# Peeling the first turn of the routed-expert pipeline loops on four engines, and of the closing add loop on VectorE

A Trainium2 kernel in raw Bass, reviewed for correctness before it was run.

## The reference

~~~python
import numpy as np
import jax
import jax.numpy as jnp
def _softmax(x, axis=-1):
    return jax.nn.softmax(x, axis=axis)
def _gelu(x):
    return jax.nn.gelu(x, approximate=True)
def _silu(x):
    return jax.nn.silu(x)
def _sigmoid(x):
    return jax.nn.sigmoid(x)
def _layernorm(x, axis=-1, eps=1e-05):
    m = jnp.mean(x, axis=axis, keepdims=True)
    v = jnp.var(x, axis=axis, keepdims=True)
    return (x - m) / jnp.sqrt(v + eps)
def _scatter_add(tgt, idx, src, axis=0):
    return tgt.at[idx].add(src)
def _segment_sum(src, seg, n):
    return jax.ops.segment_sum(src, seg, n)
kernel_name = 'mk_prb_d1_jaxref_r8_3d9be5'
def setup_inputs(seed: int=0):
    np.random.seed(seed)
    _w = jnp.asarray
    def _L0_attn_setup():
        import jax, jax.numpy as jnp
        import numpy as np
        HEADS = 16
        key = jax.random.key(seed)
        k1, k2, k3, k4 = jax.random.split(key, 4)
        C, T, E = (8, 512, 128)
        D = E // HEADS
        x = jax.random.normal(k1, (C, T, E), dtype=jnp.float32)
        Wq = jax.random.normal(k2, (D, D), dtype=jnp.float32) * (1.0 / np.sqrt(D))
        Wk = jax.random.normal(k3, (D, D), dtype=jnp.float32) * (1.0 / np.sqrt(D))
        Wv = jax.random.normal(k4, (D, D), dtype=jnp.float32) * (1.0 / np.sqrt(D))
        return {'x': x, 'Wq': Wq, 'Wk': Wk, 'Wv': Wv}
    _L0_attn_in = _L0_attn_setup()
    def _L0_ffn_setup():
        import jax, jax.numpy as jnp
        import numpy as np
        DIM = 128
        INTER = 176
        N_EXPERTS = 16
        TOPK = 2
        N_SHARED = 2
        SHARED_INTER = N_SHARED * INTER
        ROUTE_SCALE = 1.0
        key = jax.random.key(seed)
        ks = jax.random.split(key, 16)
        s = 0.02
        return {'x': jax.random.normal(ks[0], (2, 256, DIM), dtype=jnp.float32), 'gate_w': jax.random.normal(ks[1], (DIM, N_EXPERTS), dtype=jnp.float32) * s, 'gate_b': jnp.zeros((N_EXPERTS,), dtype=jnp.float32), 'w1': jax.random.normal(ks[2], (N_EXPERTS, DIM, INTER), dtype=jnp.float32) * s, 'b1': jnp.zeros((N_EXPERTS, INTER), dtype=jnp.float32), 'w3': jax.random.normal(ks[3], (N_EXPERTS, DIM, INTER), dtype=jnp.float32) * s, 'b3': jnp.zeros((N_EXPERTS, INTER), dtype=jnp.float32), 'w2': jax.random.normal(ks[4], (N_EXPERTS, INTER, DIM), dtype=jnp.float32) * s, 'b2': jnp.zeros((N_EXPERTS, DIM), dtype=jnp.float32), 'sw1': jax.random.normal(ks[5], (DIM, SHARED_INTER), dtype=jnp.float32) * s, 'sb1': jax.random.normal(ks[6], (SHARED_INTER,), dtype=jnp.float32) * s, 'sw3': jax.random.normal(ks[7], (DIM, SHARED_INTER), dtype=jnp.float32) * s, 'sb3': jax.random.normal(ks[8], (SHARED_INTER,), dtype=jnp.float32) * s, 'sw2': jax.random.normal(ks[9], (SHARED_INTER, DIM), dtype=jnp.float32) * s, 'sb2': jax.random.normal(ks[10], (DIM,), dtype=jnp.float32) * s}
    _L0_ffn_in = _L0_ffn_setup()
    _d = {'L0_attn_x': _L0_attn_in['x'], 'L0_attn_Wq': _L0_attn_in['Wq'], 'L0_attn_Wk': _L0_attn_in['Wk'], 'L0_attn_Wv': _L0_attn_in['Wv'], 'L0_ffn_gate_w': _L0_ffn_in['gate_w'], 'L0_ffn_gate_b': _L0_ffn_in['gate_b'], 'L0_ffn_w1': _L0_ffn_in['w1'], 'L0_ffn_b1': _L0_ffn_in['b1'], 'L0_ffn_w3': _L0_ffn_in['w3'], 'L0_ffn_b3': _L0_ffn_in['b3'], 'L0_ffn_w2': _L0_ffn_in['w2'], 'L0_ffn_b2': _L0_ffn_in['b2'], 'L0_ffn_sw1': _L0_ffn_in['sw1'], 'L0_ffn_sb1': _L0_ffn_in['sb1'], 'L0_ffn_sw3': _L0_ffn_in['sw3'], 'L0_ffn_sb3': _L0_ffn_in['sb3'], 'L0_ffn_sw2': _L0_ffn_in['sw2'], 'L0_ffn_sb2': _L0_ffn_in['sb2']}
    _x0 = _d['L0_attn_x']
    _d['L0_attn_x'] = jax.random.normal(jax.random.fold_in(jax.random.key(seed), 1), (16, 256, 128), dtype=_x0.dtype)
    del _x0
    return _d
def reference(L0_attn_x, L0_attn_Wq, L0_attn_Wk, L0_attn_Wv, L0_ffn_gate_w, L0_ffn_gate_b, L0_ffn_w1, L0_ffn_b1, L0_ffn_w3, L0_ffn_b3, L0_ffn_w2, L0_ffn_b2, L0_ffn_sw1, L0_ffn_sb1, L0_ffn_sw3, L0_ffn_sb3, L0_ffn_sw2, L0_ffn_sb2):
    def _L0_attn_ref(x, Wq, Wk, Wv):
        import jax, jax.numpy as jnp
        import numpy as np
        HEADS = 16
        C, T, E = x.shape
        H = HEADS
        D = E // H
        xr = x.reshape(C, T, H, D)
        q = jnp.einsum('cthd,ed->cthe', xr, Wq)
        k = jnp.einsum('cthd,ed->cthe', xr, Wk)
        v = jnp.einsum('cthd,ed->cthe', xr, Wv)
        diag_scores = jnp.einsum('cthd,cthd->cth', q, k) / jnp.sqrt(jnp.asarray(E, x.dtype))
        probs = jax.nn.softmax(diag_scores, axis=0)
        vsum = v.sum(axis=1)
        attn = probs[..., None] * vsum[:, None, :, :]
        return attn.reshape(C, T, E)
    def _L0_ffn_ref(x, gate_w, gate_b, w1, b1, w3, b3, w2, b2, sw1, sb1, sw3, sb3, sw2, sb2):
        import jax, jax.numpy as jnp
        import numpy as np
        DIM = 128
        INTER = 176
        N_EXPERTS = 16
        TOPK = 2
        N_SHARED = 2
        SHARED_INTER = N_SHARED * INTER
        ROUTE_SCALE = 1.0
        shape = x.shape
        xf = x.reshape(-1, DIM)
        logits = xf @ gate_w + gate_b
        scores = jax.nn.softmax(logits.astype(jnp.float32), axis=-1)
        top_vals, top_idx = jax.lax.top_k(scores, TOPK)
        weights = (top_vals * ROUTE_SCALE).astype(x.dtype)
        cw = (jax.nn.one_hot(top_idx, N_EXPERTS, dtype=x.dtype) * weights[..., None]).sum(axis=1)
        h = jnp.einsum('td,edh->teh', xf, w1) + b1
        g = jnp.einsum('td,edh->teh', xf, w3) + b3
        a = jax.nn.silu(h) * g
        y = jnp.einsum('teh,ehd,te->td', a, w2, cw) + cw @ b2
        z = jax.nn.silu(xf @ sw1 + sb1) * (xf @ sw3 + sb3) @ sw2 + sb2
        return (y + z).reshape(shape)
    x = L0_attn_x
    xn = _layernorm(x, axis=-1)
    x = x + _L0_attn_ref(xn, L0_attn_Wq, L0_attn_Wk, L0_attn_Wv) + _L0_ffn_ref(xn, L0_ffn_gate_w, L0_ffn_gate_b, L0_ffn_w1, L0_ffn_b1, L0_ffn_w3, L0_ffn_b3, L0_ffn_w2, L0_ffn_b2, L0_ffn_sw1, L0_ffn_sb1, L0_ffn_sw3, L0_ffn_sb3, L0_ffn_sw2, L0_ffn_sb2)
    return x
_drawn_inputs = setup_inputs
def setup_inputs(seed=0):
    import zlib
    import numpy as np
    out = dict(_drawn_inputs(seed))
    spreads = {'L0_ffn_gate_b': (0.0, 0.8),
     'L0_ffn_b1': (0.0, 0.8),
     'L0_ffn_b3': (0.0, 0.8),
     'L0_ffn_b2': (0.0, 0.8)}
    factors = {'L0_ffn_gate_w': 7.468,
     'L0_ffn_w1': 8.0,
     'L0_ffn_w3': 8.0,
     'L0_ffn_w2': 8.0,
     'L0_ffn_sw1': 8.0,
     'L0_ffn_sb1': 8.0,
     'L0_ffn_sw3': 8.0,
     'L0_ffn_sb3': 8.0,
     'L0_ffn_sw2': 8.0,
     'L0_ffn_sb2': 18.143}
    for name, (base, spread) in spreads.items():
        noise = np.random.default_rng([zlib.crc32(name.encode()), seed]).standard_normal(out[name].shape)
        drawn = base * np.exp(spread * noise) if base else spread * noise
        out[name] = jnp.asarray(drawn.astype(out[name].dtype))
    for name, factor in factors.items():
        out[name] = (out[name] * factor).astype(out[name].dtype)
    return out
~~~

## The kernel before

This version passed the check below.

~~~python
import concourse.bass as bass
from concourse import mybir
from contextlib import ExitStack
ALU = mybir.AluOpType
ACT = mybir.ActivationFunctionType
AX = mybir.AxisListType
F32 = mybir.dt.float32
BF16 = mybir.dt.bfloat16
I32 = mybir.dt.int32
U32 = mybir.dt.uint32
P = 128
C, T = 16, 256
N = C * T
NT = N // P
GT = 4
NG = NT // GT
GW = GT * P
H, D = 16, 8
NE, F = 16, 176
FH = F // 2
F2 = 2 * F
SF = 352
SCH = [(0, 128), (128, 128), (256, 96)]
NB = len(SCH)
NS = 80
UN = 8
ROW = P + 2
EPS = 1e-5
BIG = 3.0e38
NBIAS = NE * (F2 + P)
K_ID, K_BLK, K_U, K_ONE = 0, 128, 256, 384
K_BO = 512
K_REV = K_BO + H
K_TILE = K_REV + NE
K_TOK = K_TILE + NS
K_PAD = K_TOK + NT
K_EPS = K_PAD + NS
KW = K_EPS + 2
NY = 2 * N + NS * P
class Chain:
    def __init__(self, eng, sem):
        self.eng, self.sem, self.base, self.n = eng, sem, 0, 0
    def did(self, ins):
        ins.then_inc(self.sem, 1)
        self.n += 1
    def sync(self, ins=None):
        if ins is not None:
            self.did(ins)
        self.eng.wait_ge(self.sem, self.base + self.n)
    def turn(self, start, it, per):
        self.base, self.n = start + it * per, 0
    def after(self, total):
        self.base, self.n = 0, total
def build(nc, d):
    ctx = ExitStack()
    with ctx:
        def sb(name, shape, dt=F32):
            return ctx.enter_context(nc.sbuf_tensor(name, shape, dt))
        def sem(name):
            return ctx.enter_context(nc.semaphore(name))
        xslot = nc.dram_tensor("xslot", (NS * P, ROW), F32).ap()
        ydram = nc.dram_tensor("ydram", (NY, P), F32).ap()
        bdram = nc.dram_tensor("bdram", (3, NBIAS), BF16).ap()
        kc = sb("kc", [P, KW])
        ubf = sb("ubf", [P, P], BF16)
        obf = sb("obf", [P, P], BF16)
        X = sb("X", [P, NT, P])
        XR = sb("XR", [P, NT, ROW])
        xnT = sb("xnT", [P, N])
        xns = sb("xns", [P, 2, GT, P])
        xTs = sb("xTs", [P, 2, GW])
        prod = sb("prod", [P, 2, GW])
        st = sb("st", [P, NT, 6])
        mv = sb("mv", [P, 3, NT])
        rstd = sb("rstd", [P, NT])
        xsum = sb("xsum", [P, C])
        wqk = sb("wqk", [P, 3, P])
        wbd = sb("wbd", [P, 3, P])
        mbd = sb("mbd", [P, P])
        gw = sb("gw", [P, NE])
        gb = sb("gb", [P, NE])
        sb2 = sb("sb2", [P, P])
        sw1 = sb("sw1", [P, SF])
        sw3 = sb("sw3", [P, SF])
        sw2 = sb("sw2", [P, NB, P])
        sbc = sb("sbc", [P, NB, 2])
        fw = sb("fw", [P, NS * ROW])
        fill = fw[:, :].rearrange("p (s r) -> p s r", r=ROW)
        w13 = fw[:, 0:NE * F2]
        w2 = fw[0:FH, NE * F2:NE * (F2 + 2 * P)]
        braw = sb("braw", [P, NBIAS // P])
        bres = sb("bres", [P, NBIAS // P])
        bprt = sb("bprt", [P, 3, NBIAS // P], BF16)
        bsp = sb("bsp", [3, NBIAS], BF16)
        Vb = sb("Vb", [P, C, P])
        lg = sb("lg", [P, NT, NE])
        ex = sb("ex", [P, NT, NE])
        sd = sb("sd", [P, C, 2 * H])
        pr = sb("pr", [P, C, 2 * H])
        at = sb("at", [P, 2, 2, P])
        eq = sb("eq", [P, NT, NE])
        lg2 = sb("lg2", [P, NT, NE])
        m1 = sb("m1", [P, NT, NE])
        m2 = sb("m2", [P, NT, NE])
        mbf = sb("mbf", [P, NT, NE], BF16)
        tj = sb("tj", [P, NE, NT])
        gj = sb("gj", [P, NE, NT])
        one = sb("one", [P, NE * NT])
        slot = sb("slot", [P, NT, NE])
        sm = sb("sm", [P, 8, NT])
        se = sb("se", [P, 8, NE])
        ntl = sb("ntl", [P, NE], I32)
        idx = sb("idx", [P, 2, NT], I32)
        ecmp = sb("ecmp", [1, NS, NE])
        emf = sb("emf", [1, NS])
        emi = sb("emi", [1, NS], I32)
        sS = sb("sS", [P, 2, NB, GW])
        sG = sb("sG", [P, 2, NB, GW])
        Qv = sG[:].rearrange("p b c w -> p (b c w)")[:, 0:C * P].rearrange("p (c e) -> p c e", c=C)
        yl = sS[:].rearrange("p b c w -> p (b c w)")[:, 0:4 * GW].rearrange("p (b k w) -> p b k w", b=2, k=2)
        ob = sS[:].rearrange("p b c w -> p (b c w)")[:, 4 * GW:6 * GW].rearrange("p (b w) -> p b w", b=2)
        RX = sb("RX", [P, UN, ROW])
        meta = sb("meta", [P, UN, 2])
        xTs_w = xTs[:].rearrange("p b w -> p (b w)")
        rxT = xTs_w[:, 0:2 * P].rearrange("p (b w) -> p b w", b=2)
        sg = xTs_w[:, 2 * P:2 * P + 2 * F].rearrange("p (b w) -> p b w", b=2)
        ra = xTs_w[:, 2 * P + 2 * F:2 * P + 4 * F].rearrange("p (b w) -> p b w", b=2)
        raT = sb("raT", [FH, 2, 2 * P])
        yb = sb("yb", [P, UN, P])
        PS = ctx.enter_context(nc.psum_tensor("PS", [P, 8, 512], F32))
        MX, MX2, R1, R2, SUM, CW1, CW2 = range(7)
        NEX, TLF, PIN, BAS, OFF = range(5)
        ident = kc[:, K_ID:K_ID + P]
        rev_b = kc[:, K_REV:K_REV + NE].rearrange("p (a e) -> p a e", a=1).to_broadcast([P, NT, NE])
        def over_e(col):
            return col.rearrange("p (t a) -> p t a", a=1).to_broadcast([P, NT, NE])
        l_x = [sem(f"l_x{g}") for g in range(NG)]
        x_in = sem("x_in")
        l_kc, l_ws, l_sh, l_w13, l_w2, l_b = (sem(n) for n in ("l_kc", "l_ws", "l_sh", "l_w13", "l_w2", "l_b"))
        cd, ca, cp = sem("cd"), sem("ca"), sem("cp")
        k_bf, k_wbd, k_mbd, k_bprt = sem("k_bf"), sem("k_wbd"), sem("k_mbd"), sem("k_bprt")
        d_bst, d_bld, d_fill = sem("d_bst"), sem("d_bld"), sem("d_fill")
        s_var, s_std, s_xn, s_xr, s_tp, s_xt, s_xc = (sem(n) for n in ("s_var", "s_std", "s_xn", "s_xr", "s_tp", "s_xt", "s_xc"))
        s_y, s_pr, s_sc = sem("s_y"), sem("s_pr"), sem("s_sc")
        s_lg, s_dl, s_ds, s_exg, s_exa, s_q, s_v, s_vb = (sem(n) for n in ("s_lg", "s_dl", "s_ds", "s_exg", "s_exa", "s_q", "s_v", "s_vb"))
        s_m, s_rk, s_em, s_idx, s_cw = (sem(n) for n in ("s_m", "s_rk", "s_em", "s_idx", "s_cw"))
        s_up, s_sg, s_sm, s_z, s_za = (sem(n) for n in ("s_up", "s_sg", "s_sm", "s_z", "s_za"))
        s_at, s_ax, s_x2 = sem("s_at"), sem("s_ax"), sem("s_x2")
        d_sc = [sem("d_sc0"), sem("d_sc1")]
        d_rx = [sem(f"d_rx{u}") for u in range(UN)]
        d_y = [sem(f"d_y{u}") for u in range(UN)]
        r_meta, r_tp, r_xt, r_up, r_sg, r_a, r_at, r_att, r_dn, r_y = (
            sem(n) for n in ("r_meta", "r_tp", "r_xt", "r_up", "r_sg", "r_a", "r_at", "r_att", "r_dn", "r_y"))
        d_yl = [sem("d_yl0"), sem("d_yl1")]
        d_o = [sem("d_o0"), sem("d_o1")]
        p_gate = sem("p_gate")
        s_f1, s_f2 = sem("s_f1"), sem("s_f2")
        x_v = d["x"].rearrange("(t p) e -> p t e", p=P)
        out_v = d["out"].rearrange("(t p) e -> p t e", p=P)
        y_v = ydram[0:2 * N, :].rearrange("(k t p) e -> k p t e", k=2, p=P)
        xs_v = xslot.rearrange("(s p) r -> s p r", p=P)
        def j_turn(j, u, ahead):
            return loop_it[0] + (u + ahead) // UN
        loop_it = [None]
        def steps(eng, run, chain=None, per=0):
            turns = (NS - 4) // UN
            for j in range(-1, 3):
                run(j, j, True)
            start = chain.n if chain else 0
            with eng.Fori(0, turns) as it:
                loop_it[0] = it
                if chain:
                    chain.turn(start, it, per)
                for u in range(3, 3 + UN):
                    run(it * UN + u, u, False)
            if chain:
                chain.after(start + turns * per)
            for j in range(3 + turns * UN, NS + 4):
                run(j, j, True)
        def has(j, fixed):
            return not fixed or 0 <= j < NS
        block = ctx.enter_context(nc.Block())
        @block.sync
        def _(sp):
            sp.dma_start(kc[:], d["kc"]).then_inc(l_kc, 16)
            for g in range(NG):
                sp.dma_start(X[:, g * GT:(g + 1) * GT, :], x_v[:, g * GT:(g + 1) * GT, :]).then_inc(l_x[g], 16)
                if g == 0:
                    sp.dma_start(wqk[:].rearrange("p a b -> p (a b)"), d["wqk"]).then_inc(l_ws, 16)
                    sp.dma_start(gw[:], d["gate_w"]).then_inc(l_ws, 16)
                    sp.dma_start(gb[:], d["gate_b"].to_broadcast([P, NE])).then_inc(l_ws, 16)
                    sp.dma_start(sb2[:], d["sb2"].to_broadcast([P, P])).then_inc(l_ws, 16)
                    sp.dma_start(braw[:], d["biases"]).then_inc(l_b, 16)
            sp.dma_start(sw1[:], d["sw1"]).then_inc(l_sh, 16)
            sp.dma_start(sw3[:], d["sw3"]).then_inc(l_sh, 16)
            sp.dma_start(sw2[:, 0:2, :], d["sw2"][0:256, :].rearrange("(c p) n -> p c n", p=P)).then_inc(l_sh, 16)
            sp.dma_start(sw2[0:96, 2, :], d["sw2"][256:SF, :]).then_inc(l_sh, 16)
            sp.dma_start(sbc[:, 0:2, :], d["sb_a"]).then_inc(l_sh, 16)
            sp.dma_start(sbc[0:96, 2:3, :], d["sb_b"]).then_inc(l_sh, 16)
            for g in range(NG):
                sp.wait_ge(l_x[g], 16)
                sp.sem_inc(x_in, 1)
            sp.wait_ge(d_fill, 16)
            sp.dma_start(w13, d["w13"]).then_inc(l_w13, 16)
            sp.dma_start(w2, d["w2"]).then_inc(l_w2, 16)
            sp.wait_ge(k_bprt, 1)
            for k in range(3):
                sp.dma_start(bdram[k].rearrange("(p w) -> p w", p=P), bprt[:, k, :]).then_inc(d_bst, 16)
            sp.wait_ge(d_bst, 48)
            sp.dma_start(bsp[:], bdram).then_inc(d_bld, 16)
            sp.wait_ge(d_sc[0], 16 * NT)
            sp.wait_ge(d_sc[1], 16 * NT)
            def load(j, u, turn):
                if turn is not None:
                    sp.wait_ge(r_tp, j - UN + 1)
                    sp.wait_ge(r_meta, j - UN + 1)
                sp.dma_start(RX[:, u, :], xs_v[j]).then_inc(d_rx[u], 16)
            for u in range(UN):
                load(u, u, None)
            with sp.Fori(0, NS // UN - 1) as it:
                for u in range(UN):
                    load((it + 1) * UN + u, u, it)
            for u in range(UN):
                sp.wait_ge(d_y[u], 16 * (NS // UN))
            def fetch(g, b, first):
                if not first:
                    sp.wait_ge(s_f2, g - 1)
                sp.dma_start(yl[:, b, 0, :].rearrange("p (t e) -> p t e", t=GT),
                             y_v[0][:, bass.ds(g * GT, GT), :]).then_inc(d_yl[b], 16)
                sp.dma_start(yl[:, b, 1, :].rearrange("p (t e) -> p t e", t=GT),
                             y_v[1][:, bass.ds(g * GT, GT), :]).then_inc(d_yl[b], 16)
            fetch(0, 0, True)
            fetch(1, 1, True)
            with sp.Fori(0, NG // 2 - 1) as it:
                for b in range(2):
                    fetch(it * 2 + 2 + b, b, False)
            for b in range(2):
                sp.wait_ge(d_o[b], 16 * (NG // 2))
        @block.gpsimd
        def _(pool):
            ch = Chain(pool, cp)
            def gate():
                pool.sem_inc(p_gate, 1)
            pool.memset(one[:], 1.0)
            ch.did(pool.memset(fw[:, :], 0.0))
            pool.wait_ge(l_kc, 16)
            ch.sync()
            ch.did(pool.tensor_copy(fill[:, :, P:P + 1].bitcast(I32),
                                    kc[:, K_PAD:K_PAD + NS].bitcast(I32).rearrange("p (s a) -> p s a", a=1)))
            ch.did(pool.tensor_copy(XR[:, :, P:P + 1].bitcast(I32),
                                    kc[:, K_TOK:K_TOK + NT].bitcast(I32).rearrange("p (s a) -> p s a", a=1)))
            ch.sync()
            pool.dma_start(xslot.rearrange("(p s) r -> p (s r)", p=P),
                           fw[:, :]).then_inc(d_fill, 16)
            with pool.Fori(0, NG // 2) as it:
                for b in range(2):
                    g = it * 2 + b
                    pool.wait_ge(s_xn, g + 1)
                    pool.tensor_copy(XR[:, bass.ds(g * GT, GT), 0:P], xns[:, b]).then_inc(s_xr, 1)
                    pool.wait_ge(s_xt, 2 * g + 2)
                    pool.tensor_copy(xnT[:, bass.ds(g * GW, GW)], xTs[:, b]).then_inc(s_xc, 1)
            pool.tensor_tensor(Qv, xsum[:].rearrange("p (c a) -> p c a", a=1).to_broadcast([P, C, P]),
                               wbd[:, 2:3, :].to_broadcast([P, C, P]), ALU.mult).then_inc(s_q, 1)
            pool.tensor_tensor(X[:], X[:], sb2[:].rearrange("p (a e) -> p a e", a=1).to_broadcast([P, NT, P]),
                               ALU.add).then_inc(s_x2, 1)
            pool.wait_ge(d_fill, 16)
            pool.wait_ge(s_idx, 2)
            for k in range(2):
                pool.wait_ge(s_cw, k + 1)
                for t in range(NT):
                    pool.indirect_dma_start(xslot, bass.IndirectOffsetOnAxis(ap=idx[:, k, t:t + 1], axis=0),
                                            XR[:, t, :], None).then_inc(d_sc[k], 16)
            def run(j, u, fixed):
                if has(j + 1, fixed):
                    v = (u + 1) % UN
                    turn = (j + 1) // UN if fixed else None
                    pool.wait_ge(d_rx[v], 16 * (turn + 1) if fixed else j_turn(j, u, 1) * 16 + 16)
                    pool.wait_ge(d_y[v], 16 * turn if fixed else j_turn(j, u, 1) * 16)
                    gate()
                    pool.tensor_copy(meta[:, v, :], RX[:, v, P:ROW]).then_inc(r_meta, 1)
                if has(j - 3, fixed):
                    v = (u - 3) % UN
                    pool.wait_ge(r_y, j - 2)
                    pool.wait_ge(r_meta, j - 2)
                    gate()
                    pool.indirect_dma_start(ydram, bass.IndirectOffsetOnAxis(ap=meta[:, v, 0:1].bitcast(I32), axis=0),
                                            yb[:, v, :], None).then_inc(d_y[v], 16)
            steps(pool, run)
            with pool.Fori(0, NG // 2) as it:
                for b in range(2):
                    g = it * 2 + b
                    pool.wait_ge(d_yl[b], it * 32 + 32)
                    pool.tensor_tensor(yl[:, b, 0, :], yl[:, b, 0, :], yl[:, b, 1, :], ALU.add).then_inc(s_f1, 1)
        @block.vector
        def _(dve):
            ch = Chain(dve, cd)
            dve.wait_ge(l_kc, 16)
            dve.tensor_copy(ubf[:], kc[:, K_U:K_U + P])
            dve.tensor_copy(obf[:], kc[:, K_ONE:K_ONE + P]).then_inc(k_bf, 1)
            with dve.Fori(0, NG) as g:
                dve.wait_ge(x_in, g + 1)
                for t in range(GT):
                    ins = dve.bn_stats(st[:, bass.ds(g * GT + t, 1), :].rearrange("p a s -> p (a s)"),
                                       X[:, bass.ds(g * GT + t, 1), :].rearrange("p a s -> p (a s)"))
                ch.turn(0, g, 1)
                ch.did(ins)
            ch.after(NG)
            ch.sync()
            me, mo, ve, vo = (st[:, :, k] for k in (1, 4, 2, 5))
            mean, var, dm = mv[:, 0, :], mv[:, 1, :], mv[:, 2, :]
            ch.did(dve.tensor_tensor(dm, me, mo, ALU.subtract))
            ch.did(dve.tensor_tensor(mean, me, mo, ALU.add))
            ch.sync(dve.tensor_tensor(var, ve, vo, ALU.add))
            ch.did(dve.tensor_tensor(dm, dm, dm, ALU.mult))
            ch.did(dve.tensor_scalar(mean, mean, 0.5, None, ALU.mult))
            ch.sync(dve.tensor_scalar(var, var, 1.0 / P, None, ALU.mult))
            dve.scalar_tensor_tensor(out=var, in0=dm, scalar=0.25, in1=var, op0=ALU.mult, op1=ALU.add).then_inc(s_var, 1)
            dve.wait_ge(l_ws, 64)
            dve.tensor_tensor(wbd[:], wqk[:], kc[:, K_BLK:K_BLK + P].rearrange("p (a b) -> p a b", a=1)
                              .to_broadcast([P, 3, P]), ALU.mult).then_inc(k_wbd, 1)
            dve.wait_ge(s_std, 1)
            ch.sync(dve.reciprocal(rstd[:], rstd[:]))
            def norm(g, b, first):
                if not first:
                    dve.wait_ge(s_tp, g - 1)
                    dve.wait_ge(s_xr, g - 1)
                for t in range(GT):
                    ins = dve.tensor_scalar(
                        xns[:, b, t, :], X[:, bass.ds(g * GT + t, 1), :].rearrange("p a s -> p (a s)"),
                        mv[:, 0, bass.ds(g * GT + t, 1)],
                        rstd[:, bass.ds(g * GT + t, 1)], ALU.subtract, ALU.mult)
                ins.then_inc(s_xn, 1)
            def products(g, b, first):
                dve.wait_ge(s_y, g + 1)
                if not first:
                    dve.wait_ge(s_sc, g - 1)
                dve.tensor_tensor(prod[:, b, :], PS[:, 2 + b, :], xTs[:, b, :], ALU.mult).then_inc(s_pr, 1)
            norm(0, 0, True)
            norm(1, 1, True)
            for b in range(2):
                norm(2 + b, b, False)
                products(b, b, True)
            with dve.Fori(1, NG // 2 - 1) as it:
                for b in range(2):
                    norm(it * 2 + 2 + b, b, False)
                    products(it * 2 + b, b, False)
            for b in range(2):
                products(NG - 2 + b, b, False)
            dve.wait_ge(s_sc, NG)
            psL = PS[:, 4, :].rearrange("p (t e) -> p t e", e=NE)
            psS = PS[:, 5, :].rearrange("p (c r) -> p c r", c=C)
            dve.tensor_tensor(lg[:], psL, gb[:].rearrange("p (a e) -> p a e", a=1).to_broadcast([P, NT, NE]),
                              ALU.add).then_inc(s_lg, 1)
            mxa = se[:, 6:8, :].rearrange("p a e -> p (a e)")
            ch.did(dve.tensor_reduce(mxa, psS.rearrange("p c r -> p r c"), AX.X, ALU.max))
            dve.wait_ge(s_lg, 1)
            ch.sync(dve.tensor_reduce(sm[:, MX, :], lg[:], AX.X, ALU.max))
            dve.tensor_tensor(ex[:], lg[:], over_e(sm[:, MX, :]), ALU.subtract).then_inc(s_dl, 1)
            dve.tensor_tensor(sd[:], psS, mxa.rearrange("p (a r) -> p a r", a=1).to_broadcast([P, C, 2 * H]),
                              ALU.subtract).then_inc(s_ds, 1)
            def pick(logits, mx, r, m):
                ch.sync(dve.tensor_tensor(eq[:], logits[:], over_e(sm[:, mx, :]), ALU.is_equal))
                ch.sync(dve.tensor_tensor(eq[:], eq[:], rev_b, ALU.mult))
                ch.sync(dve.tensor_reduce(sm[:, r, :], eq[:], AX.X, ALU.max))
                ch.sync(dve.tensor_tensor(m[:], over_e(sm[:, r, :]), rev_b, ALU.is_equal))
            pick(lg, MX, R1, m1)
            ch.sync(dve.scalar_tensor_tensor(out=lg2[:].rearrange("p t e -> p (t e)"), in0=m1[:].rearrange("p t e -> p (t e)"),
                                             scalar=-BIG, in1=lg[:].rearrange("p t e -> p (t e)"), op0=ALU.mult, op1=ALU.add))
            ch.sync(dve.tensor_reduce(sm[:, MX2, :], lg2[:], AX.X, ALU.max))
            pick(lg2, MX2, R2, m2)
            dve.tensor_tensor(mbf[:], m1[:], m2[:], ALU.add).then_inc(s_m, 1)
            dve.wait_ge(s_exg, 1)
            ch.did(dve.tensor_reduce(sm[:, SUM, :], ex[:], AX.X, ALU.add))
            ch.sync(dve.tensor_tensor(eq[:], ex[:], m2[:], ALU.mult))
            ch.did(dve.tensor_reduce(sm[:, CW2, :], eq[:], AX.X, ALU.add))
            ch.sync(dve.reciprocal(sm[:, CW1, :], sm[:, SUM, :]))
            ch.did(dve.tensor_tensor(sm[:, CW2, :], sm[:, CW2, :], sm[:, CW1, :], ALU.mult))
            dve.tensor_copy(XR[:, :, P + 1:P + 2], sm[:, CW1, :].rearrange("p (t a) -> p t a", a=1)).then_inc(s_cw, 1)
            dve.wait_ge(s_rk, 1)
            ch.sync(dve.tensor_copy(tj[:], PS[:, 7, :].rearrange("p (t e) -> p e t", e=NE)))
            tjf, gjf = tj[:].rearrange("p e t -> p (e t)"), gj[:].rearrange("p e t -> p (e t)")
            ch.did(dve.tensor_tensor_scan(gjf, one[:], tjf, 0.0, ALU.mult, ALU.add))
            ch.sync(dve.tensor_reduce(se[:, NEX, :], tj[:], AX.X, ALU.add))
            ch.did(dve.tensor_tensor(gj[:], gj[:], tj[:], ALU.subtract))
            ch.sync(dve.tensor_scalar(ntl[:], se[:, NEX, :], 127.0, None, ALU.add))
            ch.sync(dve.tensor_scalar(ntl[:], ntl[:], 7, None, ALU.arith_shift_right))
            ch.sync(dve.tensor_copy(se[:, TLF, :], ntl[:]))
            ch.sync(dve.tensor_tensor_scan(se[:, PIN, :], one[:, 0:NE], se[:, TLF, :], 0.0, ALU.mult, ALU.add))
            ch.sync(dve.tensor_tensor(se[:, BAS, :], se[:, PIN, :], se[:, TLF, :], ALU.subtract))
            ch.sync(dve.scalar_tensor_tensor(out=se[:, OFF, :], in0=se[:, BAS, :], scalar=float(P),
                                             in1=gj[:, :, 0], op0=ALU.mult, op1=ALU.subtract))
            ch.sync(dve.tensor_tensor(slot[:], gj[:].rearrange("p e t -> p t e"),
                                      se[:, OFF:OFF + 1, :].to_broadcast([P, NT, NE]), ALU.add))
            ch.sync(dve.tensor_tensor(slot[:], slot[:], PS[:, 6, :].rearrange("p (t e) -> p t e", e=NE), ALU.add))
            ch.did(dve.tensor_tensor(eq[:], slot[:], m1[:], ALU.mult))
            ch.sync(dve.tensor_tensor(lg2[:], slot[:], m2[:], ALU.mult))
            ch.did(dve.tensor_reduce(sm[:, R1, :], eq[:], AX.X, ALU.add))
            ch.sync(dve.tensor_reduce(sm[:, R2, :], lg2[:], AX.X, ALU.add))
            dve.tensor_copy(idx[:, 0, :], sm[:, R1, :]).then_inc(s_idx, 1)
            dve.tensor_copy(idx[:, 1, :], sm[:, R2, :]).then_inc(s_idx, 1)
            ch.sync(dve.tensor_tensor(
                ecmp[:], kc[0:1, K_TILE:K_TILE + NS].rearrange("p (s a) -> p s a", a=1).to_broadcast([1, NS, NE]),
                se[0:1, PIN:PIN + 1, :].to_broadcast([1, NS, NE]), ALU.is_ge))
            ch.sync(dve.tensor_reduce(emf[:], ecmp[:], AX.X, ALU.add))
            dve.tensor_scalar(emi[:], emf[:], float(NE - 1), None, ALU.min).then_inc(s_em, 1)
            dve.wait_ge(l_b, 16)
            ch.sync(dve.tensor_copy(bprt[:, 0, :], braw[:]))
            ch.sync(dve.tensor_tensor(bres[:], braw[:], bprt[:, 0, :], ALU.subtract))
            ch.sync(dve.tensor_copy(bprt[:, 1, :], bres[:]))
            ch.sync(dve.tensor_tensor(bres[:], bres[:], bprt[:, 1, :], ALU.subtract))
            dve.tensor_copy(bprt[:, 2, :], bres[:]).then_inc(k_bprt, 1)
            def gated(g, b):
                for c, (_, m) in enumerate(SCH):
                    dve.wait_ge(s_sg, 2 * (g * NB + c) + 2)
                    dve.tensor_tensor(sS[0:m, b, c, :], sS[0:m, b, c, :], sG[0:m, b, c, :], ALU.mult).then_inc(s_sm, 1)
            def add_z(g, b):
                dve.wait_ge(s_z, g + 1)
                v = X[:, bass.ds(g * GT, GT), :].rearrange("p t e -> p (t e)")
                dve.tensor_tensor(v, PS[:, 4 + b, :], v, ALU.add).then_inc(s_za, 1)
            gated(0, 0)
            gated(1, 1)
            dve.wait_ge(s_x2, 1)
            add_z(0, 0)
            add_z(1, 1)
            dve.wait_ge(d_sc[0], 16 * NT)
            rowno = XR[:, :, P:P + 1].bitcast(I32)
            ch.did(dve.tensor_scalar(rowno, rowno, N, None, ALU.add))
            dve.wait_ge(cd, ch.n)
            dve.tensor_copy(XR[:, :, P + 1:P + 2], sm[:, CW2, :].rearrange("p (t a) -> p t a", a=1)).then_inc(s_cw, 1)
            dve.wait_ge(s_exa, 1)
            asum = se[:, 4:6, :].rearrange("p a e -> p (a e)")
            ch.sync(dve.tensor_reduce(asum, pr[:].rearrange("p c r -> p r c"), AX.X, ALU.add))
            ch.sync(dve.reciprocal(asum, asum))
            ch.sync(dve.tensor_tensor(pr[:], pr[:], asum.rearrange("p (a r) -> p a r", a=1).to_broadcast([P, C, 2 * H]), ALU.mult))
            dve.wait_ge(s_vb, C // GT)
            dve.wait_ge(s_za, 2)
            start = ch.n
            with dve.Fori(0, C) as c:
                ch.turn(start, c, 2)
                prv = pr[:, bass.ds(c, 1), :].rearrange("p a (b h) -> p (a b) h", b=2).rearrange(
                    "p b (h a) -> p b h a", a=1).to_broadcast([P, 2, H, D])
                vbv = Vb[:, bass.ds(c, 1), :].rearrange("p a (h e) -> p a h e", h=H).to_broadcast([P, 2, H, D])
                ch.sync(dve.tensor_tensor(at[:, 0].rearrange("p b (h e) -> p b h e", h=H), prv, vbv, ALU.mult))
                xv = X[:, bass.ds(c * 2, 2), :]
                ch.sync(dve.tensor_tensor(xv, xv, at[:, 0], ALU.add))
            ch.after(start + 2 * C)
            with dve.Fori(1, NG // 2) as it:
                for b in range(2):
                    gated(it * 2 + b, b)
                for b in range(2):
                    add_z(it * 2 + b, b)
            def run(j, u, fixed):
                if has(j - 0, fixed):
                    b = u % 2
                    dve.wait_ge(r_sg, j + 1)
                    dve.wait_ge(r_at, max(j - 1, 0) if fixed else j - 1)
                    dve.tensor_tensor(ra[:, b, :], sg[:, b, :], PS[:, 2 + b, F:F2], ALU.mult).then_inc(r_a, 1)
                if has(j - 2, fixed):
                    b, v = u % 2, (u - 2) % UN
                    dve.wait_ge(r_dn, j - 1)
                    dve.wait_ge(r_meta, j - 1)
                    if not fixed:
                        dve.wait_ge(d_y[v], j_turn(j, u, -2) * 16)
                    elif j - 2 >= UN:
                        dve.wait_ge(d_y[v], 16 * ((j - 2) // UN))
                    dve.tensor_scalar(yb[:, v, :], PS[:, 6 + b, 0:P], meta[:, v, 1:2], None, ALU.mult).then_inc(r_y, 1)
            steps(dve, run)
            with dve.Fori(0, NG // 2) as it:
                for b in range(2):
                    g = it * 2 + b
                    dve.wait_ge(s_f1, g + 1)
                    dve.wait_ge(d_o[b], it * 16)
                    dve.tensor_tensor(ob[:, b, :], yl[:, b, 0, :],
                                      X[:, bass.ds(g * GT, GT), :].rearrange("p t e -> p (t e)"), ALU.add).then_inc(s_f2, 1)
        @block.scalar
        def _(act):
            act.wait_ge(s_var, 1)
            act.wait_ge(l_kc, 16)
            act.activation(rstd[:], mv[:, 1, :], ACT.Sqrt,
                           bias=kc[:, K_EPS:K_EPS + 1]).then_inc(s_std, 1)
            act.wait_ge(k_mbd, 1)
            act.activation(mbd[:], PS[:, 6, 0:P], ACT.Copy).then_inc(k_mbd, 1)
            def out_xt(g, b, first):
                act.wait_ge(s_tp, g + 1)
                if not first:
                    act.wait_ge(s_y, g - 1)
                    act.wait_ge(s_pr, g - 1)
                    act.wait_ge(s_xc, g - 1)
                for k in range(2):
                    act.activation(xTs[:, b, k * T:(k + 1) * T], PS[:, b, k * T:(k + 1) * T], ACT.Copy,
                                   accum_out=xsum[:, bass.ds(g * 2 + k, 1)]).then_inc(s_xt, 1)
            out_xt(0, 0, True)
            out_xt(1, 1, True)
            with act.Fori(1, NG // 2) as it:
                for b in range(2):
                    out_xt(it * 2 + b, b, False)
            act.wait_ge(s_dl, 1)
            act.activation(ex[:].rearrange("p t e -> p (t e)"), ex[:].rearrange("p t e -> p (t e)"), ACT.Exp).then_inc(s_exg, 1)
            act.wait_ge(s_ds, 1)
            act.activation(pr[:].rearrange("p c r -> p (c r)"), sd[:].rearrange("p c r -> p (c r)"), ACT.Exp,
                           scale=float(P) ** -0.5).then_inc(s_exa, 1)
            for q, bank in enumerate((6, 7, 4, 5)):
                act.wait_ge(s_v, q + 1)
                act.activation(Vb[:, GT * q:GT * q + GT, :].rearrange("p c e -> p (c e)"), PS[:, bank, :],
                               ACT.Copy).then_inc(s_vb, 1)
            def gates(g, b, first):
                for c, (_, m) in enumerate(SCH):
                    k = c % 2 if b == 0 else (c + 1) % 2
                    act.wait_ge(s_up, g * NB + c + 1)
                    if not first:
                        act.wait_ge(s_z, g - 1)
                    act.activation(sS[0:m, b, c, :], PS[0:m, k, :], ACT.Silu, bias=sbc[0:m, c, 0:1]).then_inc(s_sg, 1)
                    act.activation(sG[0:m, b, c, :], PS[0:m, 2 + k, :], ACT.Identity, bias=sbc[0:m, c, 1:2]).then_inc(s_sg, 1)
            act.wait_ge(l_sh, 96)
            gates(0, 0, True)
            gates(1, 1, True)
            with act.Fori(1, NG // 2) as it:
                for b in range(2):
                    gates(it * 2 + b, b, False)
            def run(j, u, fixed):
                if has(j + 1, fixed):
                    b = (u + 1) % 2
                    act.wait_ge(r_tp, j + 2)
                    act.wait_ge(r_up, max(j, 0) if fixed else j)
                    act.activation(rxT[:, b, :], PS[:, b, 0:P], ACT.Copy).then_inc(r_xt, 1)
                if has(j, fixed):
                    b = u % 2
                    act.wait_ge(r_up, j + 1)
                    act.wait_ge(r_a, max(j - 1, 0) if fixed else j - 1)
                    act.activation(sg[:, b, :], PS[:, 2 + b, 0:F], ACT.Silu).then_inc(r_sg, 1)
                if has(j - 1, fixed):
                    b = (u - 1) % 2
                    act.wait_ge(r_at, j)
                    act.wait_ge(r_dn, max(j - 2, 0) if fixed else j - 2)
                    act.activation(raT[:, b, :], PS[0:FH, 4 + b, 0:2 * P], ACT.Copy).then_inc(r_att, 1)
            steps(act, run)
            with act.Fori(0, NG // 2) as it:
                for b in range(2):
                    g = it * 2 + b
                    act.wait_ge(s_f2, g + 1)
                    act.dma_start(out_v[:, bass.ds(g * GT, GT), :], ob[:, b, :].rearrange("p (t e) -> p t e", t=GT)).then_inc(d_o[b], 16)
        @block.tensor
        def _(pe):
            pe.wait_ge(k_wbd, 1)
            pe.matmul(PS[:, 6, 0:P], wbd[:, 0, :], wbd[:, 1, :], start=True, stop=True).then_inc(k_mbd, 1)
            pe.wait_ge(l_ws, 64)
            pe.wait_ge(k_mbd, 2)
            def turn(g, b, first):
                pe.wait_ge(s_xn, g + 1)
                if not first:
                    pe.wait_ge(s_xt, 2 * g - 2)
                for t in range(GT):
                    ins = pe.transpose(PS[:, b, t * P:(t + 1) * P], xns[:, b, t, :], ident)
                ins.then_inc(s_tp, 1)
            def project(g, b, first):
                pe.wait_ge(s_xt, 2 * g + 2)
                if not first:
                    pe.wait_ge(s_pr, g - 1)
                for t in range(GT):
                    pe.matmul(PS[:, 4, bass.ds((g * GT + t) * NE, NE)], xTs[:, b, t * P:(t + 1) * P], gw[:],
                              start=True, stop=True)
                pe.matmul(PS[:, 2 + b, :], mbd[:], xTs[:, b, :], start=True, stop=True).then_inc(s_y, 1)
            def scores(g, b):
                pe.wait_ge(s_pr, g + 1)
                for t in range(GT):
                    ins = pe.matmul(PS[:, 5, bass.ds((g * GT + t) * H, H)], prod[:, b, t * P:(t + 1) * P],
                                    kc[:, K_BO:K_BO + H], start=True, stop=True)
                ins.then_inc(s_sc, 1)
            def groups(it, first):
                for b in range(2):
                    turn(it * 2 + b, b, first)
                for b in range(2):
                    project(it * 2 + b, b, first)
                for b in range(2):
                    scores(it * 2 + b, b)
            groups(0, True)
            with pe.Fori(1, NG // 2) as it:
                groups(it, False)
            pe.wait_ge(s_q, 1)
            for q, bank in enumerate((6, 7, 4, 5)):
                if bank == 4:
                    pe.wait_ge(s_lg, 1)
                    pe.wait_ge(s_ds, 1)
                pe.matmul(PS[:, bank, :], kc[:, K_ONE:K_ONE + P], Qv[:, GT * q:GT * q + GT, :].rearrange("p c e -> p (c e)"),
                          start=True, stop=True).then_inc(s_v, 1)
            def up(g, b, first):
                for c, (f, m) in enumerate(SCH):
                    k = c % 2 if b == 0 else (c + 1) % 2
                    n = g * NB + c
                    if not (first and b == 0 and c < 2):
                        pe.wait_ge(s_sg, 2 * n - 2)
                    xv = xnT[:, bass.ds(g * GW, GW)]
                    pe.matmul(PS[0:m, k, :], sw1[:, f:f + m], xv, start=True, stop=True)
                    pe.matmul(PS[0:m, 2 + k, :], sw3[:, f:f + m], xv, start=True, stop=True).then_inc(s_up, 1)
            def down(g, b, first):
                pe.wait_ge(s_sm, g * NB + NB)
                if not first:
                    pe.wait_ge(s_za, g - 1)
                for t in range(GT):
                    for c, (_, m) in enumerate(SCH):
                        ins = pe.matmul(PS[:, 4 + b, t * P:(t + 1) * P], sS[0:m, b, c, t * P:(t + 1) * P],
                                        sw2[0:m, c, :], start=(c == 0), stop=(c == NB - 1))
                ins.then_inc(s_z, 1)
            pe.wait_ge(s_xc, NG)
            pe.wait_ge(l_sh, 96)
            up(0, 0, True)
            up(1, 1, True)
            pe.wait_ge(k_bf, 1)
            pe.wait_ge(s_m, 1)
            pe.wait_ge(s_vb, C // GT)
            mk = mbf[:].rearrange("p t e -> p (t e)")
            pe.matmul(PS[:, 6, :], ubf[:], mk, start=True, stop=True)
            pe.matmul(PS[:, 7, :], obf[:], mk, start=True, stop=True).then_inc(s_rk, 1)
            down(0, 0, True)
            down(1, 1, True)
            with pe.Fori(1, NG // 2) as it:
                for b in range(2):
                    up(it * 2 + b, b, False)
                for b in range(2):
                    down(it * 2 + b, b, False)
            pe.wait_ge(l_w13, 16)
            pe.wait_ge(l_w2, 16)
            pe.wait_ge(d_bld, 16)
            pe.wait_ge(s_em, 1)
            pe.wait_ge(s_sg, 2 * NG * NB)
            pe.wait_ge(s_za, NG)
            def expert(j):
                if isinstance(j, int):
                    return pe.value_load(emi[0:1, j:j + 1], min_val=0, max_val=NE - 1)
                return pe.value_load(emi[0:1, bass.ds(j, 1)], min_val=0, max_val=NE - 1)
            def run(j, u, fixed):
                if has(j + 1, fixed):
                    b, v = (u + 1) % 2, (u + 1) % UN
                    pe.wait_ge(d_rx[v], 16 * ((j + 1) // UN + 1) if fixed else j_turn(j, u, 1) * 16 + 16)
                    pe.wait_ge(r_xt, max(j, 0) if fixed else j)
                    pe.transpose(PS[:, b, 0:P], RX[:, v, 0:P], ident).then_inc(r_tp, 1)
                if has(j, fixed):
                    b = u % 2
                    e = expert(j)
                    pe.wait_ge(r_xt, j + 1)
                    pe.wait_ge(r_a, max(j - 1, 0) if fixed else j - 1)
                    pe.matmul(PS[:, 2 + b, 0:F2], obf[0:3, :], bsp[:, bass.ds(e * F2, F2)], start=True, stop=False)
                    pe.matmul(PS[:, 2 + b, 0:F2], rxT[:, b, :], w13[:, bass.ds(e * F2, F2)], start=False,
                              stop=True).then_inc(r_up, 1)
                if has(j - 1, fixed):
                    b = (u - 1) % 2
                    pe.wait_ge(r_a, j)
                    pe.wait_ge(r_att, max(j - 2, 0) if fixed else j - 2)
                    pe.transpose(PS[0:FH, 4 + b, 0:P], ra[:, b, 0:FH], ident)
                    pe.transpose(PS[0:FH, 4 + b, P:2 * P], ra[:, b, FH:F], ident).then_inc(r_at, 1)
                if has(j - 2, fixed):
                    b = u % 2
                    e = expert(j - 2)
                    pe.wait_ge(r_att, j - 1)
                    pe.wait_ge(r_y, max(j - 3, 0) if fixed else j - 3)
                    pe.matmul(PS[:, 6 + b, 0:P], obf[0:3, :], bsp[:, bass.ds(e * P + NE * F2, P)], start=True, stop=False)
                    for k in range(2):
                        ins = pe.matmul(PS[:, 6 + b, 0:P], raT[:, b, k * P:(k + 1) * P],
                                        w2[:, bass.ds(e * 2 * P + k * P, P)], start=False, stop=(k == 1))
                    ins.then_inc(r_dn, 1)
            steps(pe, run)
def constants():
    import numpy as np
    k = np.zeros((P, KW), np.float32)
    i, j = np.arange(P)[:, None], np.arange(P)[None, :]
    k[:, K_ID:K_ID + P] = i == j
    k[:, K_BLK:K_BLK + P] = i // D == j // D
    k[:, K_U:K_U + P] = i < j
    k[:, K_ONE:K_ONE + P] = 1
    k[:, K_BO:K_BO + H] = i // D == np.arange(H)[None, :]
    k[:, K_REV:K_REV + NE] = NE - np.arange(NE)
    k[:, K_TILE:K_TILE + NS] = np.arange(NS)
    kb = k.view(np.int32)
    kb[:, K_TOK:K_TOK + NT] = i + P * np.arange(NT)[None, :]
    kb[:, K_PAD:K_PAD + NS] = 2 * N + i * NS + np.arange(NS)[None, :]
    k[:, K_EPS] = EPS
    return k
def arrays_of(inp):
    import numpy as np
    a = {n: np.asarray(v) for n, v in inp.items()}
    f = "L0_ffn_"
    w13 = np.concatenate([a[f + "w1"], a[f + "w3"]], axis=2)
    b13 = np.concatenate([a[f + "b1"], a[f + "b3"]], axis=1)
    r = {
        "x": a["L0_attn_x"].reshape(N, P),
        "kc": constants(),
        "wqk": np.concatenate([np.tile(a["L0_attn_Wq"], (H, H)), np.tile(a["L0_attn_Wk"], (H, H)),
                               np.tile(a["L0_attn_Wv"].T, (H, H))], axis=1),
        "gate_w": a[f + "gate_w"], "gate_b": a[f + "gate_b"].reshape(1, NE),
        "sb2": a[f + "sb2"].reshape(1, P),
        "biases": np.concatenate([b13.reshape(-1), a[f + "b2"].reshape(-1)]).reshape(P, NBIAS // P),
        "sw1": a[f + "sw1"], "sw3": a[f + "sw3"], "sw2": a[f + "sw2"],
        "sb_a": np.stack([a[f + "sb1"][:256].reshape(2, P).T, a[f + "sb3"][:256].reshape(2, P).T], axis=2),
        "sb_b": np.stack([a[f + "sb1"][256:], a[f + "sb3"][256:]], axis=1)[:, None, :],
        "w13": w13.transpose(1, 0, 2).reshape(P, NE * F2),
        "w2": a[f + "w2"].reshape(NE, 2, FH, P).transpose(2, 0, 1, 3).reshape(FH, NE * 2 * P),
    }
    return {n: np.ascontiguousarray(v) for n, v in r.items()}
def program(arrays):
    import concourse.bacc as bacc
    nc = bacc.Bacc("TRN2", target_bir_lowering=False, num_devices=1)
    d = {n: nc.dram_tensor(f"in_{n}", v.shape, mybir.dt.from_np(v.dtype), kind="ExternalInput").ap()
         for n, v in arrays.items()}
    d["out"] = nc.dram_tensor("out_0", (N, P), F32, kind="ExternalOutput").ap()
    build(nc, d)
    return nc
def kernel(**inputs):
    from concourse.bass_utils import run_bass_kernel_spmd
    arrays = arrays_of(inputs)
    nc = program(arrays)
    r = run_bass_kernel_spmd(nc, [{f"in_{n}": v for n, v in arrays.items()}], core_ids=[0])
    return r.results[0]["out_0"].reshape(C, T, P)
~~~

## The change

The routed-expert pipeline runs 80 tiles through a skewed schedule: a straight-line prologue, a rolled loop of eight tiles per turn, and a straight-line tail. This version moves the whole first turn into the prologue, so first-use waits become constants or disappear, and the rolled loop covers only turns with a real predecessor. The closing add on VectorE gets the same treatment: its first pair of groups is emitted without the wait on the output DMA, and the loop starts at 1. Results and schedule should be unchanged.

~~~diff
--- before.py
+++ after.py
@@ -163,12 +163,12 @@
             return loop_it[0] + (u + ahead) // UN
         loop_it = [None]
         def steps(eng, run, chain=None, per=0):
             turns = (NS - 4) // UN
-            for j in range(-1, 3):
+            for j in range(-1, 3 + UN):
                 run(j, j, True)
             start = chain.n if chain else 0
-            with eng.Fori(0, turns) as it:
+            with eng.Fori(1, turns) as it:
                 loop_it[0] = it
                 if chain:
                     chain.turn(start, it, per)
                 for u in range(3, 3 + UN):
@@ -464,15 +464,19 @@
                     elif j - 2 >= UN:
                         dve.wait_ge(d_y[v], 16 * ((j - 2) // UN))
                     dve.tensor_scalar(yb[:, v, :], PS[:, 6 + b, 0:P], meta[:, v, 1:2], None, ALU.mult).then_inc(r_y, 1)
             steps(dve, run)
-            with dve.Fori(0, NG // 2) as it:
+            def close(it, first):
                 for b in range(2):
                     g = it * 2 + b
                     dve.wait_ge(s_f1, g + 1)
-                    dve.wait_ge(d_o[b], it * 16)
+                    if not first:
+                        dve.wait_ge(d_o[b], it * 16)
                     dve.tensor_tensor(ob[:, b, :], yl[:, b, 0, :],
                                       X[:, bass.ds(g * GT, GT), :].rearrange("p t e -> p (t e)"), ALU.add).then_inc(s_f2, 1)
+            close(0, True)
+            with dve.Fori(1, NG // 2) as it:
+                close(it, False)
         @block.scalar
         def _(act):
             act.wait_ge(s_var, 1)
             act.wait_ge(l_kc, 16)
~~~

## The check

The check is the build for the chip, then a run in the instruction-level simulator with its race detector on. The run must end, and the outputs must be finite and agree with the reference within bounds. The ways it can end:

A. it passes
B. a data race: two accesses to the same memory (SBUF, PSUM or DRAM) that nothing orders, a PSUM bank conflict among them
C. a semaphore race: a wait that different increments can meet, or an increment or clear that is not ordered with a wait and can change what the wait sees
D. deadlock or hang: instructions wait on each other for ever, whether the build finds the cycle, the simulator stops, or the run times out
E. NaN or inf turns up in an output or on the way
F. wrong values: finite, but they differ from the reference by more than the check allows
G. a read of memory that was never written or still holds another tile's data, or an access out of bounds
H. the build refuses the kernel: no space, an operand or instruction that the hardware rules do not allow, or a check of the builder such as low-precision accumulation
I. the chip stops the program with an error

## The review, before the run

**Coverage of tiles.** `turns = (NS - 4) // UN` is 76 // 8 = 9. The prologue now runs j = -1..10. `eng.Fori(1, turns)` runs it = 1..8 with j = it*8 + u and u = 3..10, which gives 11..74. The tail still starts at `3 + turns * UN` = 75 and ends at 83. No step is skipped or repeated. All four engines go through the same `steps`, so their counts stay matched.

**Slot and bank parity.** The peeled steps pass u = j, which is what the old trip it = 0 passed. The values u % 2, (u+1) % 8, (u-2) % 8 and (u-3) % 8 are therefore identical. PSUM banks 0/1, 2/3, 4/5 and 6/7 alternate as before.

**Fixed against rolled waits, j = 3..10.**
- GpSimd: `turn = (j + 1) // UN` is 0 for j = 3..6 and 1 for j = 7..10. The rolled form gave `0 + (u + 1) // 8`, the same number. The `d_rx` wait is 16 or 32 and the `d_y` wait is 0 or 16 in both forms. Per the Trainium skill's "DMA: Bandwidth & Descriptors", only the full 16 proves that a transfer has landed, and every such wait uses whole multiples of 16.
- VectorE: the rolled form waited for `d_y[v]` at (u-2)//8*16, which is 0 for u = 3..9 and 16 for u = 10. The fixed form omits the wait while j-2 < 8 and waits for 16 at j = 10. Only waits for zero are gone. Tiles 1..7 are the first writes of `yb[:, 1..7, :]`, so nothing is in flight there.
- TensorE and ScalarE: `max(j - 1, 0)`, `max(j, 0)` and `max(j - 2, 0)` equal the rolled values once j >= 3. The `r_y` wait `max(j - 3, 0)` is 0 at j = 3, as before.

**Buffer reuse.** `RX` slots are refilled by sync only after `r_tp` and `r_meta` reach j-UN+1. `meta` is overwritten only after `d_y[v]`. `ra`, `sg`, `rxT` and `raT` alternate by parity behind `r_at`, `r_a`, `r_up` and `r_dn`. None of these edges has changed. A loop boundary no longer falls between j = 2 and j = 3, but the explicit semaphores order that step as they do the steps inside a turn.

**Chain accounting.** `chain.turn(start, it, per)` would be off by one turn with a loop starting at 1. No call passes a chain: all four are `steps(eng, run)`.

**Loop variable.** `j_turn` reads `loop_it[0]` only when `fixed` is false, since the conditional expressions are lazy. The prologue never touches a stale or empty value.

**Closing add.** `close(0, True)` handles g = 0 and 1, and the loop handles it = 1..3 with g = 2..7, so `s_f2` still receives NG = 8 increments. The removed waits were `d_o[b] >= 0`. At it = 1 the wait is 16, the completion of the previous store from `ob[:, b, :]`. Sync's final wait of 16*4 on each `d_o` is met by ScalarE's unchanged four trips. `bass.ds(g * GT, GT)` with an integer g is already used by `add_z(0, 0)`.

**Aliases.** `yl` and `ob` live in `sS`, and `rxT`, `sg` and `ra` live in `xTs`. Their first writes keep the earlier predecessors, such as TensorE's `s_sg` and `s_za` waits before the pipeline and sync's `d_y` waits before `fetch`.

**Operands and values.** The integer branch of `expert` reads `emi[0:1, j:j+1]` for j up to 10, within 80. `emi` is complete after `s_em`. The arithmetic and its order are unchanged, so no new numerical risk appears.

**Least trusted place.** TensorE's longer straight-line prologue has 11 + 9 = 20 `value_load` calls, against 16 in the loop body and 12 in the tail. Each value is used at once by two or three matmuls, so live ranges are short and register allocation should cope.

Chances: A 94%, B 1.5%, C 1%, D 1%, E 0.3%, F 0.7%, G 0.3%, H 1%, I 0.2%.

Forecast: A

## The result

The version passed the check.

## Which parts matter

Each of these was run through the same check:

- the change without its part at lines 167 to 170 (from `for j in range(-1, 3):`) of the kernel before: passed the check
- the change without its part at lines 472 to 475 (from `dve.wait_ge(d_o[b], it * 16)`) of the kernel before: deadlocked ("DeadlockException: Deadlock detected! / simulate(): machine quiescent with 7 timeline(s) still parked — deadlock: /   core 0 I-4053: parked on SemWait { wait: SyncWait { sync_type: semaphore, id: 97, ant_name: Some("barrier_Pool_Activation_PE_DVE_SP_release"), wait_mode: sem_ge_imm, wait_value: Some(1), wait_reg: None }, receive_overhead_ns: 12 }")

## Why

**What changed in substance.** Both peels emit the same work in the same order; they only move a loop boundary and drop waits for zero. The version passed, and a run that kept only the closing peel, with `steps` as before, also passed. So the two peels are independent in that direction. No run keeps the `steps` peel beside the old closing loop.

**Coverage.** `turns` is (80 - 4) // 8 = 9. The prologue `range(-1, 3 + UN)` covers j = -1..10. `eng.Fori(1, turns)` covers trips 1..8 with u = 3..10, so j = 11..74. The tail begins at `3 + turns * UN` = 75. The two edits have to move together:
- With the longer prologue and `Fori(0, turns)`, steps 3..10 would be emitted twice. The `r_` counts would then run eight ahead of the tile index and release waits early (not run).
- With `Fori(1, turns)` and the old prologue, TensorE would have transposed only tiles 0..3. At j = 11 it would wait for `d_rx[4]` to reach 32, while sync's load of tile 12 waits for `r_tp` to reach 5 and only four transposes were made, so it would hang (not run).

**Waits in the peeled turn.** The fixed forms give the numbers that trip 0 gave.
- On GpSimd, `turn = (j + 1) // UN` equals `j_turn(j, u, 1)` when `it` is 0 and u = j.
- On VectorE, the rolled `d_y[v]` wait was 0 for u = 3..9 and 16 for u = 10. The fixed branch `elif j - 2 >= UN` emits nothing for j = 3..9 and 16 at j = 10. The seven lost waits were for zero and guarded the first writes of `yb` slots 1..7. If that test had been `j - 2 > UN`, j = 10 would have overwritten `yb` slot 0 with no direct wait on the scatter that reads it. The `r_meta` wait for 9 would still have ordered the two, since GpSimd copies tile 8's `meta` only after `d_y[0]` reaches 16 (not run).
- `max(j - 1, 0)` and its kin equal the rolled values from j = 3 on, and parities agree because u = j.

**Chain base.** `chain.turn(start, it, per)` would be one turn too high now that the loop starts at 1. Every call is `steps(eng, run)`, so that path is dead.

**Closing add.** `close(0, True)` makes groups 0 and 1, and the loop from 1 makes groups 2..7. That keeps `s_f2` at 8. The dropped wait was `d_o[b] >= 0`. From trip 1 the wait is 16 per earlier store of the same `ob` half.

**What the deadlocked run shows.** Undoing lines 472 to 475 leaves `def close(it, first):` from line 468 in place and takes away both calls. The closing adds are then never emitted, and `s_f2` stays at 0.

In code order, the sync block comes first. After the two free fetches, `fetch(2, 0, False)` waits at `sp.wait_ge(s_f2, g - 1)` for 1. GpSimd comes next, and its second trip waits on `d_yl[0]` for 64, while the first fetch has given only 32. VectorE, the holder, follows with nothing left after `steps(dve, run)`. ScalarE's block is next and waits at `act.wait_ge(s_f2, g + 1)` for 1. Sync and ScalarE wait for VectorE, and GpSimd waits for sync.

The tool text names only one parked wait, on the `barrier_Pool_Activation_PE_DVE_SP_release` semaphore. That fits engines which finished and stand at a common barrier, but the mapping is inferred.

**What is not settled.** This run proves that the calls are needed. It does not test the `if not first` guard, since the guard went with the calls. By the arithmetic, keeping the wait for zero would be harmless (not run).

## On a chip

Nothing shown ran on a chip, so the cost or gain of the longer straight-line code is open. The full-16 waits that guard each DMA slot match the completion rule in the Trainium skill's "DMA: Bandwidth & Descriptors", and the change does not touch them. Whether timing on silicon brings out anything the simulator does not model is not known from what is shown.

## The review in hindsight

The forecast was right. The deciding step was setting the fixed waits beside the rolled ones for j = 3..10, above all the `d_y[v]` wait, where "Only waits for zero are gone" came from evaluating (u-2)//8 for each u. The coverage count of -1..10, 11..74 and 75..83 closed the other main way to fail.

The review also noticed that `chain.turn` would be off by one turn with a loop starting at 1, and closed it by the absence of any caller passing a chain. That is a real trap left in the helper for a later edit.

The place it trusted least, 20 `value_load` calls in TensorE's prologue, caused no trouble: the version built and ran to the end. Of the review's claim about eight `s_f2` increments, the deadlocked run bears out that they are needed, since with none of them sync and ScalarE cannot go on; it does not test the number eight.

## What to carry to other kernels

When the first trip of a loop is peeled, check that the straight-line part, the new loop range and the tail cover every index once, and evaluate each wait of the peeled trip in both forms. A `wait_ge` whose target on that trip was zero orders nothing and can go; dropping any other wait whose order something still needs takes another edge that gives the same order. When a loop body becomes a function, count the calls as well as the body: a definition without its calls emits no increments, and engines that wait for those increments hang.
